# A change to a kernel

A Trainium2 kernel in raw Bass. Each change is traced through the code before it is run; then its result is given, and at the end why.

## The inputs

From the reference program:

~~~python
kernel_name = 'mk_flamingo_gated_d1_seqx_r8_2db9c7'
~~~

The reference program's inputs, by name, type and shape:

~~~text
x: float32 [4, 256, 256]
ctx_2048: float32 [4, 512, 256]
mask_BxS2_bk0: bool [4, 512]
g_xattn: float32 [1]
g_ffn: float32 [1]
L0_ffn_w1: float32 [1024, 256]
L0_ffn_w2: float32 [256, 1024]
~~~

## The kernel

This version passes the check below. Lines that stand in the diff are not repeated here, as marked.

~~~python
from contextlib import ExitStack
import concourse.bass as bass
from concourse import mybir
F32 = mybir.dt.float32
F32R = mybir.dt.float32r
BF16 = mybir.dt.bfloat16
F16 = mybir.dt.float16
I16 = mybir.dt.int16
ALU = mybir.AluOpType
ACT = mybir.ActivationFunctionType
AX = mybir.AxisListType
P = 128
BANK = 512
EPS = 1e-5
QMAX = 127.0
MASKED = 1e30
def gated_block(nc, x, ctx_in, mask, g_xattn, g_ffn, w1, w2, out):
    B, S, D = x.shape
    M = ctx_in.shape[1]
    H = w1.shape[0]
    RT = S // P
    NT = B * RT
    KD = D // P
    MT = M // P
    HT = H // P
# ... lines 26 to 31 stand in the diff
        def ps(name, shape, dt):
            return stack.enter_context(nc.psum_tensor(name, shape, dt))
        def sem(name):
            return stack.enter_context(nc.semaphore(name))
        x_sb = sb("x_sb", [P, NT, D], F32)
        c_sb = sb("c_sb", [P, B, MT, D], F32)
        w1_sb = sb("w1_sb", [P, HT, D], F32)
        w2_sb = sb("w2_sb", [P, KD, H], F32)
        mask_sb = sb("mask_sb", [B, M], mask.dtype)
        ident = sb("ident", [P, P], F32)
        ident16 = sb("ident16", [P, P], F16)
        ones = sb("ones", [P, P], F32)
        batch_row = sb("batch_row", [P, B, P], BF16)
        power = sb("power", [P, RT], F32)
        mask_bias = sb("mask_bias", [P, M], BF16)
        gate_rows = sb("gate_rows", [P, 8], F32)
        valid = sb("valid", [B, 1], F32)
        gates = sb("gates", [P, 8], F32)
        tanh_g = sb("tanh_g", [P, 2], F32)
        gate_b = sb("gate_b", [P, B], F32)
        stats1 = sb("stats1", [P, NT, 6], F32)
        mv1 = sb("mv1", [P, NT, 2], F32)
        var1 = sb("var1", [P, NT], F32)
        rstd1 = sb("rstd1", [P, NT], F32)
        xs = sb("xs", [P, NT, D], F32)
        xsT = sb("xsT", [P, KD, NT * P], F32)
        cT = sb("cT", [P, B, KD, M], F32)
        c_hi = sb("c_hi", [P, B, MT, D], F32R)
        c_lo = sb("c_lo", [P, B, MT, D], F32R)
        neg_max = sb("neg_max", [P, NT], F32)
        row_sum = sb("row_sum", [P, NT], F32)
        E = sb("E", [P, EBUF, M], F32)
        ET_hi = sb("ET_hi", [P, EBUF, MT * P], F32R)
        ET_lo = sb("ET_lo", [P, EBUF, MT * P], F32R)
        inv_sum = sb("inv_sum", [P, NT], F32)
        readout_scale = sb("readout_scale", [P, NT], F32)
        x1 = sb("x1", [P, NT, D], F32)
        stats2 = sb("stats2", [P, NT, 6], F32)
        mv2 = sb("mv2", [P, NT, 2], F32)
        var2 = sb("var2", [P, NT], F32)
        rstd2 = sb("rstd2", [P, NT], F32)
        x1c = sb("x1c", [P, NT, D], F32)
        absmax1 = sb("absmax1", [P, NT], F32)
        amax1 = sb("amax1", [P, NT], F32)
        step1 = sb("step1", [P, NT], F32)
        inv_step1 = sb("inv_step1", [P, NT], F32)
        qscale1 = sb("qscale1", [P, NT], F32)
# ... lines 79 to 85 stand in the diff
        w1q = sb("w1q", [P, HT, D], I16)
        w2q = sb("w2q", [P, KD, H], I16)
        w1T = sb("w1T", [P, KD, H], BF16)
        w2T = sb("w2T", [P, HT, D], BF16)
        h = sb("h", [P, HBUF, H], F32)
        absmax2 = sb("absmax2", [P, NT], F32)
        step2 = sb("step2", [P, NT], F32)
        qscale2 = sb("qscale2", [P, NT], F32)
        descale2 = sb("descale2", [P, NT], F32)
# ... lines 95 to 101 stand in the diff
        def halves(ap):
# ... lines 103 to 114 stand in the diff
        mask_ok = sem("mask_ok")
        valid_ok = sem("valid_ok")
        gate_rows_ok = sem("gate_rows_ok")
        gates_mm = sem("gates_mm")
        gates_ok = sem("gates_ok")
        tanh_ok = sem("tanh_ok")
        gate_b_ok = sem("gate_b_ok")
        stats1_ok = sem("stats1_ok")
        mv1_ok = sem("mv1_ok")
        var1_ok = sem("var1_ok")
        rstd1_ok = sem("rstd1_ok")
        xs_ok = sem("xs_ok")
        xs_tr = sem("xs_tr")
        xsT_ok = sem("xsT_ok")
        c_tr = sem("c_tr")
        cT_ok = sem("cT_ok")
        c_hi_ok = sem("c_hi_ok")
        c_lo_ok = sem("c_lo_ok")
        scores_mm = sem("scores_mm")
        max_ok = sem("max_ok")
        exp_ok = sem("exp_ok")
        e_tr = sem("e_tr")
        ET_hi_ok = sem("ET_hi_ok")
        ET_lo_ok = sem("ET_lo_ok")
        readout_mm = sem("readout_mm")
        inv_sum_ok = sem("inv_sum_ok")
        readout_scale_ok = sem("readout_scale_ok")
        x1_ok = sem("x1_ok")
        stats2_ok = sem("stats2_ok")
        mv2_ok = sem("mv2_ok")
        var2_ok = sem("var2_ok")
        rstd2_ok = sem("rstd2_ok")
        x1c_ok = sem("x1c_ok")
        absmax1_ok = sem("absmax1_ok")
        amax1_ok = sem("amax1_ok")
        step1_ok = sem("step1_ok")
        inv_step1_ok = sem("inv_step1_ok")
        qscale1_ok = sem("qscale1_ok")
        descale1_ok = sem("descale1_ok")
        q1_ok = sem("q1_ok")
        q1_tr = sem("q1_tr")
        q1T_ok = sem("q1T_ok")
        w_abs_ok = sem("w_abs_ok")
        w_sum_mm = sem("w_sum_mm")
        w_mean_ok = sem("w_mean_ok")
        w_inv_ok = sem("w_inv_ok")
        k2_ok = sem("k2_ok")
        wq_ok = sem("wq_ok")
        w_tr = sem("w_tr")
        wT_ok = sem("wT_ok")
        hidden_mm = sem("hidden_mm")
        gelu_ok = sem("gelu_ok")
        absmax2_ok = sem("absmax2_ok")
        step2_ok = sem("step2_ok")
        qscale2_ok = sem("qscale2_ok")
        descale2_ok = sem("descale2_ok")
        q2_ok = sem("q2_ok")
        q2_tr = sem("q2_tr")
        q2T_ok = sem("q2T_ok")
# ... lines 174 to 179 stand in the diff
                sp.dma_start(x_sb[:, RT * b:RT * b + RT, :],
                             x[b].rearrange("(p i) d -> p i d", i=RT)).then_inc(x_in[b], 16)
            def load_c(b):
                sp.dma_start(c_sb[:, b, :, :],
# ... lines 184 to 216 stand in the diff
                t = slice(RT * b, RT * b + RT)
                pool.wait_ge(mv1_ok, RT * (b + 1))
# ... lines 219 to 227 stand in the diff
            def quant1_scales(b):
                t = slice(RT * b, RT * b + RT)
                pool.wait_ge(mv2_ok, RT * (b + 1))
                pool.tensor_scalar(var2[:, t], mv2[:, t, 1], EPS, 1.0, ALU.add, ALU.mult).then_inc(var2_ok, 1)
                pool.wait_ge(var2_ok, b + 1)
                pool.tensor_tensor(rstd2[:, t], var2[:, t], power[:, :], ALU.pow).then_inc(rstd2_ok, 1)
                pool.wait_ge(rstd2_ok, b + 1)
                pool.wait_ge(absmax1_ok, b + 1)
                pool.tensor_tensor(amax1[:, t], absmax1[:, t], rstd2[:, t], ALU.mult).then_inc(amax1_ok, 1)
                pool.wait_ge(amax1_ok, b + 1)
                pool.tensor_scalar(step1[:, t], amax1[:, t], EPS, 1.0 / QMAX, ALU.max, ALU.mult)\
# ... lines 239 to 264 stand in the diff
        @block.scalar
        def _(act):
            def copy_xsT(b):
                act.wait_ge(xs_tr, b + 1)
                act.activation(xsT[:, :, RT * P * b:RT * P * (b + 1)],
                               tr[:, 0, :].rearrange("p (k r) -> p k r", k=KD), ACT.Copy).then_inc(xsT_ok, 1)
# ... lines 271 to 328 stand in the diff
            copy_q2T(NT - 1)
        @block.vector
        def _(dve):
            def ln1_stats(b):
                dve.wait_ge(x_in[b], 16)
                for t in range(RT * b, RT * b + RT):
                    dve.bn_stats(stats1[:, t, :], x_sb[:, t, :]).then_inc(stats1_ok, 1)
                for t in range(RT * b, RT * b + RT):
                    dve.wait_ge(stats1_ok, t + 1)
                    dve.bn_aggr(mv1[:, t, :], stats1[:, t, :]).then_inc(mv1_ok, 1)
            def normalise(b):
                dve.wait_ge(rstd1_ok, b + 1)
                for t in range(RT * b, RT * b + RT):
                    dve.tensor_scalar(xs[:, t, :], x_sb[:, t, :], mv1[:, t, 0:1], rstd1[:, t:t + 1],
                                      ALU.subtract, ALU.mult).then_inc(xs_ok, 1)
            def row_max(t):
                dve.wait_ge(scores_mm, t + 1)
                dve.tensor_reduce(neg_max[:, t:t + 1], big[:, t % RT, :], AX.X, ALU.max, negate=True)\
# ... lines 347 to 354 stand in the diff
                dve.reciprocal(inv_sum[:, t], row_sum[:, t]).then_inc(inv_sum_ok, 1)
                dve.wait_ge(inv_sum_ok, b + 1)
                dve.tensor_scalar(readout_scale[:, t], inv_sum[:, t], gate_b[:, b:b + 1], None, ALU.mult)\
                    .then_inc(readout_scale_ok, 1)
            def add_readout(t):
                dve.wait_ge(readout_mm, t + 1)
                if t % RT == 0:
                    dve.wait_ge(readout_scale_ok, t // RT + 1)
                dve.scalar_tensor_tensor(x1[:, t, :], po[:, t % 2, 0:D], readout_scale[:, t:t + 1], x_sb[:, t, :],
                                         ALU.mult, ALU.add).then_inc(x1_ok, 1)
            def ln2_stats(b):
                tiles = range(RT * b, RT * b + RT)
                for t in tiles:
                    dve.wait_ge(x1_ok, t + 1)
                    dve.bn_stats(stats2[:, t, :], x1[:, t, :]).then_inc(stats2_ok, 1)
                for t in tiles:
                    dve.wait_ge(stats2_ok, t + 1)
                    dve.bn_aggr(mv2[:, t, :], stats2[:, t, :]).then_inc(mv2_ok, 1)
                for t in tiles:
                    dve.wait_ge(mv2_ok, t + 1)
                    dve.tensor_scalar(x1c[:, t, :], x1[:, t, :], mv2[:, t, 0:1], None, ALU.subtract)\
                        .then_inc(x1c_ok, 1)
# ... lines 377 to 411 stand in the diff
                else:
                    dst = w2T[:, :, P * (c - 2):P * (c - 1)]
                    src = src.rearrange("p (j n) -> p j n", j=HT)
                dve.tensor_scalar(dst, src, -1.0, None, ALU.max).then_inc(wT_ok, 1)
            def hidden_absmax(t):
                dve.wait_ge(gelu_ok, t + 1)
                dve.tensor_reduce(absmax2[:, t:t + 1], h[:, t % HBUF, :], AX.X, ALU.max,
                                  apply_absolute_value=True).then_inc(absmax2_ok, 1)
                dve.wait_ge(absmax2_ok, t + 1)
                dve.tensor_scalar(step2[:, t:t + 1], absmax2[:, t:t + 1], EPS, 1.0 / QMAX, ALU.max, ALU.mult)\
                    .then_inc(step2_ok, 1)
                dve.wait_ge(step2_ok, t + 1)
                dve.reciprocal(qscale2[:, t:t + 1], step2[:, t:t + 1]).then_inc(qscale2_ok, 1)
            def quant2(t):
                dve.wait_ge(qscale2_ok, t + 1)
                if t >= HBUF:
                    dve.wait_ge(q2_tr, t - HBUF + 1)
                dve.tensor_scalar(q2[:, t % HBUF, :], h[:, t % HBUF, :], qscale2[:, t:t + 1], QMAX,
                                  ALU.mult, ALU.min).then_inc(q2_ok, 1)
            def add_ffn(t):
                dve.wait_ge(ffn_mm, t + 1)
# ... lines 433 to 469 stand in the diff
                if b == B - 1:
                    copy_wT(2)
# ... lines 472 to 488 stand in the diff
        def _(pe):
            def transpose_xs(b):
                for k in range(KD):
                    for i in range(RT):
                        t = RT * b + i
                        pe.wait_ge(xs_ok, t + 1)
                        last = pe.transpose(tr[:, 0, (k * RT + i) * P:(k * RT + i + 1) * P],
                                            xs[:, t, k * P:(k + 1) * P], ident[:, :])
                last.then_inc(xs_tr, 1)
            def transpose_ctx(b):
                pe.wait_ge(c_in[b], 16)
                if b >= 1:
                    pe.wait_ge(cT_ok, KD * b)
                for k in range(KD):
                    for j in range(MT):
                        last = pe.transpose(big[:, 2 + k, j * P:(j + 1) * P], c_sb[:, b, j, k * P:(k + 1) * P],
                                            ident[:, :])
                    last.then_inc(c_tr, 1)
# ... lines 507 to 514 stand in the diff
                    last = pe.matmul(big[:, t % RT, :], xsT[:, k, t * P:(t + 1) * P], cT[:, b, k, :],
                                     start=False, stop=(k == KD - 1))
                last.then_inc(scores_mm, 1)
# ... lines 518 to 531 stand in the diff
                for j in range(MT):
                    pe.matmul(dst, ET_hi[:, e, j * P:(j + 1) * P], c_hi[:, b, j, :], start=(j == 0), stop=False)
                    pe.matmul(dst, ET_hi[:, e, j * P:(j + 1) * P], c_lo[:, b, j, :], start=False, stop=False)
                pe.wait_ge(ET_lo_ok, t + 1)
                for j in range(MT):
                    last = pe.matmul(dst, ET_lo[:, e, j * P:(j + 1) * P], c_hi[:, b, j, :], start=False,
                                     stop=(j == MT - 1))
# ... lines 539 to 546 stand in the diff
                                            q1[:, RT * b + i, k * P:(k + 1) * P].bitcast(F16), ident16[:, :])
# ... lines 548 to 554 stand in the diff
                        src = w1q[:, 4 * c + j, k * P:(k + 1) * P] if c < 2 else w2q[:, c - 2, j * P:(j + 1) * P]
# ... lines 556 to 569 stand in the diff
                pe.wait_ge(q2_ok, t + 1)
                if t >= 2:
                    pe.wait_ge(q2T_ok, t - 1)
                dst = tr[:, (t + 1) % 2, :].bitcast(F16)
                for j in range(HT):
                    last = pe.transpose(dst[:, j * P:(j + 1) * P], q2[:, t % HBUF, j * P:(j + 1) * P].bitcast(F16),
                                        ident16[:, :])
# ... lines 577 to 648 stand in the diff
    import numpy as _np
    import concourse.bacc as _bacc
    from concourse import mybir as _mybir
    from concourse.bass_utils import run_bass_kernel_spmd as _run
    nc = _bacc.Bacc("TRN2", target_bir_lowering=False, num_devices=1)
    arrays, args = {}, []
    for name in _INS:
        a = _np.ascontiguousarray(inputs[name])
        arrays[f"in_{name}_dram"] = a
        args.append(nc.dram_tensor(f"in_{name}_dram", a.shape, _mybir.dt.from_np(a.dtype), kind="ExternalInput").ap())
    for i, (shape, dtype) in enumerate(_OUTS):
        dt = _mybir.dt.from_np(_np.dtype(dtype))
        args.append(nc.dram_tensor(f"out_{i}_dram", shape, dt, kind="ExternalOutput").ap())
    gated_block(nc, *args)
    r = _run(nc, [arrays], core_ids=[0])
    got = tuple(r.results[0][f"out_{i}_dram"] for i in range(len(_OUTS)))
    return got[0]
~~~

## The check

Each version is built for the chip and then run in the instruction-level simulator with its race detector on. The run must end, and the outputs must be finite and agree with the reference within bounds. A version can fail by a data race, a semaphore race, a deadlock, NaN or inf, wrong values, a read of memory that it has not written, or a refusal by the build. The simulator fills memory that was never written with NaN and refuses most reads of bytes that still belong to an earlier tile.

## Change 1, to the kernel above

~~~diff
--- before.py
+++ after.py
@@ -26,6 +26,7 @@
     assert RT == 2 and KD == 2 and MT == 4 and M == BANK and H == 2 * BANK and HT == 8 and B == 4
     HBUF = 4
     EBUF = 4
+    WARM = 8
     with ExitStack() as stack:
         def sb(name, shape, dt):
             return stack.enter_context(nc.sbuf_tensor(name, shape, dt))
@@ -79,7 +80,7 @@
         descale1 = sb("descale1", [P, NT], F32)
         q1 = sb("q1", [P, NT, D], I16)
         q1T = sb("q1T", [P, KD, NT, P], BF16)
-        w_abs = sb("w_abs", [P, 2], F32)
+        w_abs = sb("w_abs", [P, 4], F32)
         w_mean = sb("w_mean", [P, 2], F32)
         w_inv = sb("w_inv", [P, 2], F32)
         k2 = sb("k2", [P, 1], F32)
@@ -95,7 +96,10 @@
         q2 = sb("q2", [P, HBUF, H], I16)
         q2T = sb("q2T", [P, HBUF, H], BF16)
         y = x1c
-        w_junk = h[:, 0:2, :].rearrange("p a n -> p (a n)")
+        w_junk = h[:, 0, :]
+        w_halves = [[w1_sb[:, 4 * n:4 * n + 4, :].rearrange("p j d -> p (j d)") for n in range(2)],
+                    [w2_sb[:, n, :] for n in range(2)]]
+        warm = sb("warm", [P, BANK], BF16)
         big = ps("big", [P, 4, BANK], F32)
         tr = ps("tr", [P, 2, BANK], F32)
         po = ps("po", [P, 2, BANK], F32)
@@ -103,12 +107,15 @@
             return ap.bitcast(I16)
         x_in = [sem(f"x_in{b}") for b in range(B)]
         c_in = [sem(f"c_in{b}") for b in range(B)]
-        w1_in = sem("w1_in")
-        w2_in = sem("w2_in")
+        w_in = [sem(f"w{i + 1}_in") for i in range(2)]
         mask_in = sem("mask_in")
         g_in = sem("g_in")
         out_done = sem("out_done")
         cleared = sem("cleared")
+        warm_ok = sem("warm_ok")
+        ones_ok = sem("ones_ok")
+        bias_cleared = sem("bias_cleared")
+        gate_rows_cleared = sem("gate_rows_cleared")
         ident_ok = sem("ident_ok")
         ident16_ok = sem("ident16_ok")
         rows_ok = sem("rows_ok")
@@ -174,6 +181,14 @@
         ffn_mm = sem("ffn_mm")
         y_ok = sem("y_ok")
         block = stack.enter_context(nc.Block())
+        def e_bank(t):
+            return tr[:, 1, :] if t % RT == 0 else big[:, 0, :]
+        def q1_bank(b):
+            return tr[:, 0, :] if b + 1 < B else po[:, 1, :]
+        def w_bank(c):
+            return tr[:, 0, :] if c == 2 else big[:, 1, :]
+        def hidden_banks(t):
+            return 2 * ((t + 1) % 2)
         @block.sync
         def _(sp):
             def load_x(b):
@@ -184,33 +199,29 @@
                              ctx_in[b].rearrange("(p j) d -> p j d", j=MT)).then_inc(c_in[b], 16)
             load_x(0)
             load_c(0)
+            sp.dma_start(mask_sb[:, :], mask).then_inc(mask_in, 16)
             load_x(1)
-            sp.dma_start(w1_sb[:, :, :], w1.rearrange("(j p) d -> p j d", p=P)).then_inc(w1_in, 16)
             load_c(1)
+            sp.dma_start(w1_sb[:, :, :], w1.rearrange("(j p) d -> p j d", p=P)).then_inc(w_in[0], 16)
             load_x(2)
-            sp.dma_start(w2_sb[:, :, :], w2.rearrange("(i p) n -> p i n", p=P)).then_inc(w2_in, 16)
             load_c(2)
+            sp.dma_start(w2_sb[:, :, :], w2.rearrange("(i p) n -> p i n", p=P)).then_inc(w_in[1], 16)
             load_x(3)
             load_c(3)
-            for b in range(B):
-                sp.wait_ge(y_ok, RT * (b + 1))
-                sp.dma_start(out[b].rearrange("(p i) d -> p i d", i=RT),
-                             y[:, RT * b:RT * b + RT, :]).then_inc(out_done, 16)
-            sp.wait_ge(out_done, 16 * B)
+            for t in range(NT):
+                b, i = t // RT, t % RT
+                sp.wait_ge(y_ok, t + 1)
+                sp.dma_start(out[b].rearrange("(p i) d -> p i d", i=RT)[:, i, :], y[:, t, :]).then_inc(out_done, 16)
+            sp.wait_ge(out_done, 16 * NT)
         @block.gpsimd
         def _(pool):
             pool.memset(ident[:, :], 0.0).then_inc(cleared, 1)
-            pool.memset(mask_bias[:, :], 0.0).then_inc(cleared, 1)
-            pool.memset(batch_row[:, :, :], 0.0).then_inc(cleared, 1)
-            pool.memset(gate_rows[:, :], 0.0).then_inc(cleared, 1)
-            pool.wait_ge(cleared, 4)
-            pool.dma_start(mask_sb[:, :], mask).then_inc(mask_in, 16)
-            pool.dma_start(gate_rows[0:1, B:B + 1], g_xattn.rearrange("(a n) -> a n", a=1)).then_inc(g_in, 16)
-            pool.dma_start(gate_rows[0:1, B + 1:B + 2], g_ffn.rearrange("(a n) -> a n", a=1)).then_inc(g_in, 16)
+            pool.wait_ge(cleared, 1)
             pool.affine_select(out=ident[:, :], in_=ident[:, :], compare_op=ALU.not_equal, fill=1.0, base=0,
                                pattern=[[-1, P]], channel_multiplier=1).then_inc(ident_ok, 1)
             pool.memset(power[:, :], -0.5)
-            pool.memset(ones[:, :], 1.0)
+            pool.memset(batch_row[:, :, :], 0.0).then_inc(cleared, 1)
+            pool.wait_ge(cleared, 2)
             pool.affine_select(out=batch_row[:, :, :], in_=batch_row[:, :, :], compare_op=ALU.not_equal, fill=1.0,
                                base=0, pattern=[[-1, B], [0, P]], channel_multiplier=1).then_inc(rows_ok, 1)
             def ln1_rstd(b):
@@ -219,9 +230,7 @@
                 pool.tensor_scalar(var1[:, t], mv1[:, t, 1], EPS, float(D), ALU.add, ALU.mult).then_inc(var1_ok, 1)
                 pool.wait_ge(var1_ok, b + 1)
                 pool.tensor_tensor(rstd1[:, t], var1[:, t], power[:, :], ALU.pow).then_inc(rstd1_ok, 1)
-            def split_ctx(b):
-                pool.wait_ge(c_in[b], 16)
-                pool.tensor_copy(c_hi[:, b, :, :], c_sb[:, b, :, :]).then_inc(c_hi_ok, 1)
+            def split_c_lo(b):
                 pool.wait_ge(c_hi_ok, b + 1)
                 pool.tensor_tensor(c_lo[:, b, :, :], c_sb[:, b, :, :], c_hi[:, b, :, :].bitcast(F32),
                                    ALU.subtract).then_inc(c_lo_ok, 1)
@@ -239,26 +248,36 @@
                     .then_inc(step1_ok, 1)
                 pool.wait_ge(inv_step1_ok, b + 1)
                 pool.tensor_tensor(qscale1[:, t], inv_step1[:, t], rstd2[:, t], ALU.mult).then_inc(qscale1_ok, 1)
+            def descale_rows1(b):
+                t = slice(RT * b, RT * b + RT)
+                pool.wait_ge(step1_ok, b + 1)
                 pool.wait_ge(w_mean_ok, 1)
                 pool.tensor_scalar(descale1[:, t], step1[:, t], w_mean[:, 0:1], 1.0, ALU.mult, ALU.mult)\
                     .then_inc(descale1_ok, 1)
             ln1_rstd(0)
             pool.wait_ge(mask_in, 16)
+            pool.wait_ge(bias_cleared, 1)
             pool.tensor_scalar(mask_bias[0:B, :].rearrange("b (j p) -> b j p", j=MT),
                                mask_sb[:, :].rearrange("b (p j) -> b j p", j=MT),
                                MASKED, -MASKED, ALU.mult, ALU.add).then_inc(mask_ok, 1)
             ln1_rstd(1)
-            split_ctx(0)
+            split_c_lo(0)
             ln1_rstd(2)
-            split_ctx(1)
+            split_c_lo(1)
+            quant1_scales(0)
+            descale_rows1(0)
             ln1_rstd(3)
-            split_ctx(2)
-            quant1_scales(0)
-            split_ctx(3)
-            for b in range(1, B):
-                quant1_scales(b)
+            split_c_lo(2)
+            quant1_scales(1)
+            descale_rows1(1)
+            split_c_lo(3)
+            quant1_scales(2)
+            descale_rows1(2)
             pool.wait_ge(k2_ok, 1)
             for t in range(NT):
+                if t == 3:
+                    quant1_scales(3)
+                    descale_rows1(3)
                 pool.wait_ge(step2_ok, t + 1)
                 pool.tensor_scalar(descale2[:, t:t + 1], step2[:, t:t + 1], k2[:, :], 1.0, ALU.mult, ALU.mult)\
                     .then_inc(descale2_ok, 1)
@@ -271,58 +290,77 @@
             def copy_cT(b, k):
                 act.wait_ge(c_tr, KD * b + k + 1)
                 act.activation(cT[:, b, k, :], big[:, 2 + k, :], ACT.Copy).then_inc(cT_ok, 1)
+            def split_c_hi(b):
+                act.wait_ge(c_in[b], 16)
+                act.activation(c_hi[:, b, :, :], c_sb[:, b, :, :], ACT.Copy).then_inc(c_hi_ok, 1)
             def exp(t):
                 act.wait_ge(max_ok, t + 1)
                 if t >= EBUF:
                     act.wait_ge(e_tr, t - EBUF + 1)
                 act.activation(E[:, t % EBUF, :], big[:, t % RT, :], ACT.Exp, bias=neg_max[:, t:t + 1],
                                accum_out=row_sum[:, t:t + 1]).then_inc(exp_ok, 1)
-            def copy_ET_hi(t):
+            def split_ET_hi(t):
                 act.wait_ge(e_tr, t + 1)
                 if t >= EBUF:
                     act.wait_ge(readout_mm, t - EBUF + 1)
-                act.activation(ET_hi[:, t % EBUF, :], tr[:, (t + 1) % 2, :], ACT.Copy).then_inc(ET_hi_ok, 1)
-            def weight_abs(i, w_in, w):
-                act.wait_ge(w_in, 16)
-                act.activation(w_junk, w[:, :, :].rearrange("p a b -> p (a b)"), ACT.Abs,
-                               accum_out=w_abs[:, i:i + 1]).then_inc(w_abs_ok, 1)
+                act.activation(ET_hi[:, t % EBUF, :], e_bank(t), ACT.Copy).then_inc(ET_hi_ok, 1)
+            def weight_abs(i, half):
+                n = 2 * i + half
+                act.wait_ge(w_in[i], 16)
+                if n > 0:
+                    act.wait_ge(w_abs_ok, n)
+                act.activation(w_junk, w_halves[i][half], ACT.Abs, accum_out=w_abs[:, n:n + 1])\
+                    .then_inc(w_abs_ok, 1)
+            def copy_q1T(b):
+                act.wait_ge(q1_tr, b + 1)
+                act.activation(q1T[:, :, RT * b:RT * b + RT, :],
+                               halves(q1_bank(b))[:, 0:RT * KD * P].rearrange(
+                                   "p (k i r) -> p k i r", k=KD, i=RT), ACT.Copy).then_inc(q1T_ok, 1)
             def gelu(t):
                 act.wait_ge(hidden_mm, t + 1)
-                if t == 0:
-                    act.wait_ge(descale1_ok, 1)
-                if t % RT == 0:
-                    act.wait_ge(descale1_ok, t // RT + 1)
+                act.wait_ge(descale1_ok, t // RT + 1)
                 if t >= HBUF:
                     act.wait_ge(q2_ok, t - HBUF + 1)
-                b0 = 2 * (t % 2)
-                act.activation(h[:, t % HBUF, :], big[:, b0:b0 + 2, :].rearrange("p a n -> p (a n)"), ACT.Gelu,
+                n = hidden_banks(t)
+                act.activation(h[:, t % HBUF, :], big[:, n:n + 2, :].rearrange("p a n -> p (a n)"), ACT.Gelu,
                                scale=descale1[:, t:t + 1]).then_inc(gelu_ok, 1)
             def copy_q2T(t):
                 act.wait_ge(q2_tr, t + 1)
                 if t >= HBUF:
                     act.wait_ge(ffn_mm, t - HBUF + 1)
                 act.activation(q2T[:, t % HBUF, :], halves(tr[:, (t + 1) % 2, :]), ACT.Copy).then_inc(q2T_ok, 1)
-            copy_xsT(0)
+            act.wait_ge(gate_rows_cleared, 1)
+            act.dma_start(gate_rows[0:1, B:B + 1], g_xattn.rearrange("(a n) -> a n", a=1)).then_inc(g_in, 16)
+            act.dma_start(gate_rows[0:1, B + 1:B + 2], g_ffn.rearrange("(a n) -> a n", a=1)).then_inc(g_in, 16)
             copy_cT(0, 0)
             copy_cT(0, 1)
-            act.wait_ge(gates_ok, 1)
-            act.activation(tanh_g[:, :], gates[:, B:B + 2], ACT.Tanh).then_inc(tanh_ok, 1)
+            copy_xsT(0)
+            split_c_hi(0)
             for b in range(B):
+                if b >= 2:
+                    copy_q1T(b - 2)
                 exp(RT * b)
                 if b + 1 < B:
+                    split_c_hi(b + 1)
+                exp(RT * b + 1)
+                if b == 0:
+                    act.wait_ge(gates_ok, 1)
+                    act.activation(tanh_g[:, :], gates[:, B:B + 2], ACT.Tanh).then_inc(tanh_ok, 1)
+                split_ET_hi(RT * b)
+                split_ET_hi(RT * b + 1)
+                if b + 1 < B:
                     copy_xsT(b + 1)
-                exp(RT * b + 1)
-                if b + 1 < B:
                     copy_cT(b + 1, 0)
                     copy_cT(b + 1, 1)
-                copy_ET_hi(RT * b)
-                copy_ET_hi(RT * b + 1)
-                if b == 0:
-                    weight_abs(0, w1_in, w1_sb)
-                    act.wait_ge(w_abs_ok, 1)
-                    weight_abs(1, w2_in, w2_sb)
-            for t in range(NT):
+                if b < 2:
+                    weight_abs(b, 0)
+                    weight_abs(b, 1)
+            gelu(0)
+            copy_q1T(B - 2)
+            for t in range(1, NT):
                 gelu(t)
+                if t == 5:
+                    copy_q1T(B - 1)
                 if t >= 2:
                     copy_q2T(t - 2)
             copy_q2T(NT - 2)
@@ -347,8 +385,8 @@
                     .then_inc(max_ok, 1)
             def split_ET_lo(t):
                 dve.wait_ge(ET_hi_ok, t + 1)
-                dve.tensor_tensor(ET_lo[:, t % EBUF, :], tr[:, (t + 1) % 2, :],
-                                  ET_hi[:, t % EBUF, :].bitcast(F32), ALU.subtract).then_inc(ET_lo_ok, 1)
+                dve.tensor_tensor(ET_lo[:, t % EBUF, :], e_bank(t), ET_hi[:, t % EBUF, :].bitcast(F32),
+                                  ALU.subtract).then_inc(ET_lo_ok, 1)
             def readout_scales(b):
                 t = slice(RT * b, RT * b + RT)
                 dve.wait_ge(exp_ok, RT * (b + 1))
@@ -377,35 +415,28 @@
                 dve.wait_ge(x1c_ok, RT * (b + 1))
                 dve.tensor_reduce(absmax1[:, RT * b:RT * b + RT], x1c[:, RT * b:RT * b + RT, :], AX.X, ALU.max,
                                   apply_absolute_value=True).then_inc(absmax1_ok, 1)
-            def quant1(b):
+            def invert_step1(b):
                 t = slice(RT * b, RT * b + RT)
                 dve.wait_ge(step1_ok, b + 1)
                 dve.reciprocal(inv_step1[:, t], step1[:, t]).then_inc(inv_step1_ok, 1)
+            def quant1(b):
                 dve.wait_ge(qscale1_ok, b + 1)
                 for t in range(RT * b, RT * b + RT):
                     dve.tensor_scalar(q1[:, t, :], x1c[:, t, :], qscale1[:, t:t + 1], QMAX, ALU.mult, ALU.min)\
                         .then_inc(q1_ok, 1)
-            def copy_q1T(b):
-                dve.wait_ge(q1_tr, b + 1)
-                bank = 1 if b + 1 < B else 0
-                dve.tensor_copy(q1T[:, :, RT * b:RT * b + RT, :],
-                                halves(tr[:, bank, :])[:, 0:RT * KD * P].rearrange(
-                                    "p (k i r) -> p k i r", k=KD, i=RT)).then_inc(q1T_ok, 1)
-            def weight_means():
-                dve.wait_ge(w_sum_mm, 1)
-                dve.tensor_scalar(w_mean[:, :], tr[:, 1, 0:2], 1.0 / (H * D), EPS, ALU.mult, ALU.max)\
+            def weight_mean(i):
+                dve.wait_ge(w_sum_mm, i + 1)
+                dve.tensor_scalar(w_mean[:, i:i + 1], tr[:, 1, 0:1], 1.0 / (H * D), EPS, ALU.mult, ALU.max)\
                     .then_inc(w_mean_ok, 1)
-                dve.wait_ge(w_mean_ok, 1)
-                dve.reciprocal(w_inv[:, :], w_mean[:, :]).then_inc(w_inv_ok, 1)
-                dve.wait_ge(tanh_ok, 1)
-                dve.tensor_tensor(k2[:, :], w_mean[:, 1:2], tanh_g[:, 1:2], ALU.mult).then_inc(k2_ok, 1)
-                dve.wait_ge(w_inv_ok, 1)
+                dve.wait_ge(w_mean_ok, i + 1)
+                dve.reciprocal(w_inv[:, i:i + 1], w_mean[:, i:i + 1]).then_inc(w_inv_ok, 1)
             def quant_weight(i, wq, w):
+                dve.wait_ge(w_inv_ok, i + 1)
                 dve.tensor_scalar(wq[:, :, :], w[:, :, :], w_inv[:, i:i + 1], 1.0, ALU.mult, ALU.min)\
                     .then_inc(wq_ok, 1)
             def copy_wT(c):
                 dve.wait_ge(w_tr, c + 1)
-                src = halves((po[:, 1, :], po[:, 1, :], big[:, 2, :], big[:, 3, :])[c])
+                src = halves(w_bank(c))
                 if c < 2:
                     dst = w1T[:, :, 4 * P * c:4 * P * (c + 1)]
                     src = src.rearrange("p (k n) -> p k n", k=KD)
@@ -433,37 +464,52 @@
                 dve.wait_ge(descale2_ok, t + 1)
                 dve.scalar_tensor_tensor(y[:, t, :], po[:, t % 2, 0:D], descale2[:, t:t + 1], x1[:, t, :],
                                          ALU.mult, ALU.add).then_inc(y_ok, 1)
+            dve.memset(warm[:, :], 0.0).then_inc(warm_ok, 1)
+            dve.memset(gate_rows[:, :], 0.0).then_inc(gate_rows_cleared, 1)
+            dve.memset(mask_bias[:, :], 0.0).then_inc(bias_cleared, 1)
+            dve.memset(ones[:, :], 1.0).then_inc(ones_ok, 1)
             ln1_stats(0)
             dve.wait_ge(ident_ok, 1)
             dve.tensor_copy(ident16[:, :], ident[:, :]).then_inc(ident16_ok, 1)
             normalise(0)
+            ln1_stats(1)
             dve.wait_ge(mask_in, 16)
             dve.tensor_reduce(valid[:, :], mask_sb[:, :], AX.X, ALU.max).then_inc(valid_ok, 1)
             dve.wait_ge(valid_ok, 1)
+            dve.wait_ge(gate_rows_cleared, 1)
             dve.tensor_scalar(gate_rows[0:B, 0:B], ident[0:B, 0:B], valid[:, :], None, ALU.mult)\
                 .then_inc(gate_rows_ok, 1)
-            ln1_stats(1)
-            dve.wait_ge(gates_mm, 1)
-            dve.tensor_copy(gates[:, :], tr[:, 1, 0:8]).then_inc(gates_ok, 1)
             normalise(1)
-            dve.wait_ge(tanh_ok, 1)
-            dve.tensor_scalar(gate_b[:, :], gates[:, 0:B], tanh_g[:, 0:1], None, ALU.mult).then_inc(gate_b_ok, 1)
             for b in range(B):
+                if b >= 1:
+                    ln2_stats(b - 1)
                 row_max(RT * b)
-                row_max(RT * b + 1)
                 if b + 2 < B:
                     ln1_stats(b + 2)
-                    normalise(b + 2)
-                if b >= 1:
-                    quant1(b - 1)
+                if 1 <= b < 3:
+                    weight_mean(b - 1)
+                row_max(RT * b + 1)
+                if b == 0:
+                    dve.wait_ge(gates_mm, 1)
+                    dve.tensor_copy(gates[:, :], tr[:, 1, 0:8]).then_inc(gates_ok, 1)
                 if b == 1:
                     quant_weight(0, w1q, w1_sb)
                 if b == 2:
                     quant_weight(1, w2q, w2_sb)
+                    dve.tensor_tensor(k2[:, :], w_mean[:, 1:2], tanh_g[:, 1:2], ALU.mult).then_inc(k2_ok, 1)
+                if b >= 1:
+                    invert_step1(b - 1)
+                if b + 2 < B:
+                    normalise(b + 2)
                 if b == 0:
+                    dve.wait_ge(tanh_ok, 1)
+                    dve.tensor_scalar(gate_b[:, :], gates[:, 0:B], tanh_g[:, 0:1], None, ALU.mult)\
+                        .then_inc(gate_b_ok, 1)
                     dve.wait_ge(gate_b_ok, 1)
                 readout_scales(b)
                 split_ET_lo(RT * b)
+                if b >= 1:
+                    quant1(b - 1)
                 split_ET_lo(RT * b + 1)
                 if 1 <= b < B - 1:
                     copy_wT(b - 1)
@@ -472,17 +518,15 @@
                     copy_wT(3)
                 add_readout(RT * b)
                 add_readout(RT * b + 1)
-                if b == 0:
-                    weight_means()
-                if b >= 1:
-                    copy_q1T(b - 1)
-                ln2_stats(b)
-            quant1(B - 1)
-            copy_q1T(B - 1)
             for t in range(NT + 2):
                 if t < NT:
                     hidden_absmax(t)
                     quant2(t)
+                if t == 1:
+                    ln2_stats(B - 1)
+                if t == 2:
+                    invert_step1(B - 1)
+                    quant1(B - 1)
                 if t >= 2:
                     add_ffn(t - 2)
         @block.tensor
@@ -507,8 +551,12 @@
             def scores(t):
                 b = t // RT
                 pe.wait_ge(xsT_ok, b + 1)
-                if t >= RT:
-                    pe.wait_ge(exp_ok, t - RT + 1)
+                if t % RT == 0 and t >= RT:
+                    pe.wait_ge(ET_lo_ok, t)
+                if t % RT == 1 and 2 <= b:
+                    pe.wait_ge(wT_ok, b - 1)
+                elif t % RT == 1 and b == 1:
+                    pe.wait_ge(exp_ok, t - 1)
                 pe.matmul(big[:, t % RT, :], batch_row[:, b, :], mask_bias[:, :], start=True, stop=False)
                 for k in range(KD):
                     pe.wait_ge(cT_ok, KD * b + k + 1)
@@ -518,14 +566,15 @@
             def transpose_E(t):
                 pe.wait_ge(exp_ok, t + 1)
                 for j in range(MT):
-                    last = pe.transpose(tr[:, (t + 1) % 2, j * P:(j + 1) * P], E[:, t % EBUF, j * P:(j + 1) * P],
+                    last = pe.transpose(e_bank(t)[:, j * P:(j + 1) * P], E[:, t % EBUF, j * P:(j + 1) * P],
                                         ident[:, :])
                 last.then_inc(e_tr, 1)
             def readout(t):
                 b, e = t // RT, t % EBUF
                 pe.wait_ge(ET_hi_ok, t + 1)
-                pe.wait_ge(c_hi_ok, b + 1)
-                pe.wait_ge(c_lo_ok, b + 1)
+                if t % RT == 0:
+                    pe.wait_ge(c_hi_ok, b + 1)
+                    pe.wait_ge(c_lo_ok, b + 1)
                 if t >= 2:
                     pe.wait_ge(x1_ok, t - 1)
                 dst = po[:, t % 2, 0:D]
@@ -539,8 +588,7 @@
                 last.then_inc(readout_mm, 1)
             def transpose_q1(b):
                 pe.wait_ge(q1_ok, RT * (b + 1))
-                bank = 1 if b + 1 < B else 0
-                dst = tr[:, bank, :].bitcast(F16)
+                dst = q1_bank(b).bitcast(F16)
                 for k in range(KD):
                     for i in range(RT):
                         last = pe.transpose(dst[:, (k * RT + i) * P:(k * RT + i + 1) * P],
@@ -548,7 +596,7 @@
                 last.then_inc(q1_tr, 1)
             def transpose_w(c):
                 pe.wait_ge(wq_ok, 1 if c < 2 else 2)
-                dst = (po[:, 1, :], po[:, 1, :], big[:, 2, :], big[:, 3, :])[c].bitcast(F16)
+                dst = w_bank(c).bitcast(F16)
                 n = 0
                 for k in range(KD if c < 2 else 1):
                     for j in range(4 if c < 2 else HT):
@@ -556,14 +604,21 @@
                         last = pe.transpose(dst[:, n * P:(n + 1) * P], src.bitcast(F16), ident16[:, :])
                         n += 1
                 last.then_inc(w_tr, 1)
+            def sum_weight_abs(i):
+                pe.wait_ge(w_abs_ok, 2 * (i + 1))
+                pe.wait_ge(ET_lo_ok, RT * i + 1)
+                for half in range(2):
+                    last = pe.matmul(tr[:, 1, 0:1], ones[:, :], w_abs[:, 2 * i + half:2 * i + half + 1],
+                                     start=(half == 0), stop=(half == 1))
+                last.then_inc(w_sum_mm, 1)
             def hidden(t):
-                b = t // RT
+                b, bank = t // RT, hidden_banks(t)
                 pe.wait_ge(q1T_ok, b + 1)
                 if t >= 2:
                     pe.wait_ge(gelu_ok, t - 1)
                 for k in range(KD):
                     for n in range(2):
-                        last = pe.matmul(big[:, 2 * (t % 2) + n, :], q1T[:, k, t, :],
+                        last = pe.matmul(big[:, bank + n, :], q1T[:, k, t, :],
                                          w1T[:, k, n * BANK:(n + 1) * BANK], start=(k == 0), stop=(k == KD - 1))
                 last.then_inc(hidden_mm, 1)
             def transpose_q2(t):
@@ -577,72 +632,75 @@
                 last.then_inc(q2_tr, 1)
             def ffn_out(t):
                 pe.wait_ge(q2T_ok, t + 1)
-                pe.wait_ge(y_ok if t >= 2 else x1_ok, t - 1 if t >= 2 else NT - 1 + t)
+                if t >= 2:
+                    pe.wait_ge(y_ok, t - 1)
                 for j in range(HT):
                     last = pe.matmul(po[:, t % 2, 0:D], q2T[:, t % HBUF, j * P:(j + 1) * P], w2T[:, j, :],
                                      start=(j == 0), stop=(j == HT - 1))
                 last.then_inc(ffn_mm, 1)
+            pe.wait_ge(warm_ok, 1)
+            for _ in range(WARM):
+                pe.matmul(po[:, 1, :], warm[:, 0:P], warm[:, :], start=True, stop=True)
             pe.wait_ge(ident_ok, 1)
             transpose_ctx(0)
             transpose_xs(0)
-            pe.wait_ge(gate_rows_ok, 1)
-            pe.wait_ge(g_in, 32)
             pe.wait_ge(rows_ok, 1)
-            pe.matmul(tr[:, 1, 0:8], ones[:, :], gate_rows[:, :], start=True, stop=True).then_inc(gates_mm, 1)
             pe.wait_ge(mask_ok, 1)
             pe.wait_ge(ident16_ok, 1)
             for b in range(B):
                 scores(RT * b)
                 scores(RT * b + 1)
+                if b == 0:
+                    pe.wait_ge(gate_rows_ok, 1)
+                    pe.wait_ge(g_in, 32)
+                    pe.wait_ge(ones_ok, 1)
+                    pe.matmul(tr[:, 1, 0:8], ones[:, :], gate_rows[:, :], start=True, stop=True)\
+                        .then_inc(gates_mm, 1)
+                    pe.wait_ge(xsT_ok, 1)
+                if b >= 2:
+                    pe.wait_ge(q1T_ok, b - 1)
                 if b + 1 < B:
-                    if b >= 1:
-                        pe.wait_ge(ET_lo_ok, RT * b)
-                    else:
-                        pe.wait_ge(xsT_ok, 1)
                     transpose_xs(b + 1)
                     transpose_ctx(b + 1)
+                else:
+                    pe.wait_ge(wT_ok, 2)
+                    hidden(0)
+                    transpose_w(2)
                 if b == 0:
                     pe.wait_ge(gates_ok, 1)
-                elif b == 1:
-                    pe.wait_ge(w_mean_ok, 1)
-                else:
-                    pe.wait_ge(q1T_ok, b - 1)
+                elif b < 3:
+                    pe.wait_ge(w_mean_ok, b)
                 transpose_E(RT * b)
-                pe.wait_ge(xsT_ok, min(b + 2, B))
-                if b == B - 1:
-                    pe.wait_ge(ET_lo_ok, RT * b)
                 transpose_E(RT * b + 1)
-                if 1 <= b < B - 1:
-                    pe.wait_ge(x1_ok, RT * b)
-                    transpose_w(b - 1)
-                if b == B - 1:
-                    transpose_w(2)
-                    transpose_w(3)
+                if b >= 1:
+                    transpose_w(b - 1 if b + 1 < B else 3)
                 readout(RT * b)
-                if 1 <= b < B - 1:
-                    pe.wait_ge(wT_ok, b)
                 readout(RT * b + 1)
-                if b == 0:
-                    pe.wait_ge(w_abs_ok, 2)
-                    pe.wait_ge(ET_lo_ok, 1)
-                    pe.matmul(tr[:, 1, 0:2], ones[:, :], w_abs[:, :], start=True, stop=True).then_inc(w_sum_mm, 1)
-                else:
-                    pe.wait_ge(ET_lo_ok, RT * b + 1)
+                if b < 2:
+                    sum_weight_abs(b)
+                if b >= 1:
+                    if b + 1 < B:
+                        pe.wait_ge(xsT_ok, b + 2)
+                    else:
+                        pe.wait_ge(wT_ok, 4)
                     transpose_q1(b - 1)
-            pe.wait_ge(wT_ok, 4)
-            hidden(0)
+            pe.wait_ge(ET_lo_ok, NT)
             hidden(1)
-            pe.wait_ge(ET_lo_ok, NT)
-            transpose_q1(B - 1)
+            hidden(2)
             for t in range(NT):
+                if t == 1:
+                    pe.wait_ge(q1T_ok, B - 1)
+                transpose_q2(t)
+                if t + 3 < NT:
+                    if t == 3:
+                        pe.wait_ge(y_ok, 2)
+                        transpose_q1(B - 1)
+                    hidden(t + 3)
                 if t == 0:
-                    pe.wait_ge(q1T_ok, B - 1)
-                if t == 1:
-                    pe.wait_ge(q1T_ok, B)
-                transpose_q2(t)
-                if t + 2 < NT:
-                    hidden(t + 2)
-                ffn_out(t)
+                    pe.wait_ge(x1_ok, NT)
+                if t >= 1:
+                    ffn_out(t - 1)
+            ffn_out(NT - 1)
 _INS = ['x', 'ctx_2048', 'mask_BxS2_bk0', 'g_xattn', 'g_ffn', 'L0_ffn_w1', 'L0_ffn_w2']
 _OUTS = [((4, 256, 256), 'float32')]
 def kernel(**inputs):
~~~

### Trace

1. Hunks in order.
   - WARM=8 and a new SBUF tensor `warm` (1024 B). `w_abs` goes to 4 columns. `w_junk` becomes `h[:, 0, :]`, with `w_halves` as its inputs.
   - `w_in[2]`, `warm_ok`, `ones_ok`, `bias_cleared` and `gate_rows_cleared` are new.
   - Bank helpers: `e_bank` (even tr1, odd big0), `q1_bank` (tr0, last po1), `w_bank` (c==2 tr0, else big1), `hidden_banks` (even t: 2,3; odd t: 0,1).
   - SP takes the mask load and stores per tile.
   - Pool loses the c_hi copy, three memsets and the DMAs; `descale_rows1` is split out.
   - ACT gains `split_c_hi`, `copy_q1T`, halved weight sums and the gate DMAs.
   - DVE gains memsets, per-weight means and `invert_step1`, and is reordered.
   - PE gains warm matmuls and `sum_weight_abs`, and is reordered.

2. Space, in bytes per partition, since it is tight. Through `k2`: x_sb 8192, c_sb 16384, w1/w2 16384, mask_sb at most 2048 for a 4-byte dtype, constants and gates 3428, LN1 320, xs/xsT 16384, cT/c_hi/c_lo 49152, E/ET 24576, x1/x1c 16384, small statistics 640, q1/q1T 8192, w_abs to k2 36. That is 162120. Adding w1q/w2q/w1T/w2T 16384, h 16384, 128, q2/q2T 16384 and warm 1024 gives 212424. The Trainium skill's SBUF page puts usable space at about 208 KiB, so about 212,800. It fits by about 400; rounding the small tensors to 32 B costs 184 and still fits. Coarser padding is unseen, a small residual risk.

3. Initial fills. `gate_rows` is memset by DVE; ACT waits `gate_rows_cleared` before its DMAs into columns 4 and 5, and DVE waits it before writing columns 0:4. The bytes are disjoint, and PE waits `gate_rows_ok`, `g_in` 32 and `ones_ok`. Pool waits `bias_cleared` and `mask_in` before writing `mask_bias`. `warm` is awaited by `warm_ok`. Is `power` ordered before the pow? The memset carries no increment, but it precedes the `batch_row` memset on Pool, which does. Pool's own wait on `cleared` 2 follows that memset's increment, so it covers the `power` memset too.

4. tr0 through the batches. xs(0), copied under xsT_ok 1; PE waits it before xs(1). xs(2) follows scores(2), which waited xsT_ok 2. Then `pe.wait_ge(xsT_ok, b + 2)` = 3 precedes q1(0). At b=2, q1T_ok 1 precedes xs(3), and xsT_ok 4 precedes q1(1). At b=3, q1T_ok 2 precedes transpose_w(2), wT_ok 4 precedes q1(2), and q1T_ok 3 precedes transpose_q2(1). Each reuse has its wait.

5. tr1: gates, then gates_ok 1, then E(0). The weight sum waits `ET_lo_ok` 1; w_mean_ok 1 precedes E(2); sum 1 waits ET_lo_ok 3; w_mean_ok 2 precedes E(4). E(6) is covered by scores(6)'s `ET_lo_ok` 6, and transpose_q2(0) by `ET_lo_ok` NT.

6. big0: scores(0), then E(1) under exp_ok 2. scores(2) waits `ET_lo_ok` 2, which covers both readers, since the DVE split follows ET_hi_ok. Middle trip: scores(4) waits 4. Last: hidden(1) waits 8.
   big1: scores(3) waits exp_ok 2; transpose_w(0) follows E(3)'s exp_ok 4; scores(5) waits wT_ok 1; scores(7) wT_ok 2; transpose_w(3) follows exp_ok 8; hidden(1) follows wT_ok 4. Row maxima finish before their exps through `max_ok`, so DVE and ACT do not meet in a bank.

7. big2/3: transpose_ctx(b) waits cT_ok 2b; hidden(0) comes after scores(6), which waited cT_ok 8. hidden(2) waits gelu_ok 1.
   po1: warm matmuls precede readout(1) on PE. ffn_out(1) follows x1_ok 8. At t=3, `pe.wait_ge(y_ok, 2)` clears po1 before q1(3); hidden(6) waits q1T_ok 4 before ffn_out(3) reuses it. This was the tightest reuse, and it is ordered.

8. Could the middle deadlock? At b=1 DVE runs ln2_stats(0), row_max(2), ln1_stats(3), weight_mean(0). The latter needs PE's sum 0, placed before scores(2), and ACT's weight halves, placed before exp(2). Then row_max(3), quant_weight(0), invert_step1(0): Pool, after split_c_lo(1) (c_hi_ok 2 comes between exp(0) and exp(1)), supplies step1. Pool's descale_rows1(0) needs w_mean_ok 1, already behind DVE. ln1_rstd(3) needs mv1_ok 8, also done, so normalise(3) advances. No cycle.

9. b=3: ACT copy_q1T(1) needs q1(1), issued at the end of b=2. PE does hidden(0) after wT_ok 2, and transpose_w(2) after wq_ok 2; E(6) and E(7) need exps on ACT, which do not need gelu. DVE quant1(2) needs Pool's batch-2 scales, after c_hi_ok 4. copy_wT(2) and (3) come before add_readout(6), while PE issues transpose_w(3) before readout(6). That pairing advances.

10. Tail. DVE t=2: absmax(2) raises step2_ok to 3; Pool does descale2(2), then quant1_scales(3), whose mv2_ok 8 and absmax1_ok 4 come from DVE t=1. invert_step1(3) and quant1(3) follow, then add_ffn(0), fed by ffn_out(0) at PE t=1. DVE t=3 gives y_ok 2 using ffn_out(1) from PE t=2. PE t=3 then issues q1(3); ACT copies it after gelu(5), whose hidden(5) was issued at PE t=2. hidden(6) follows, then gelu(6) with descale1_ok 4 from Pool. copy_q2T(3) comes after copy_q1T(3), and transpose_q2(3) was issued earlier. hidden(7) is issued at t=4, and the later trips only drain.

11. Buffer reuse. y(t) overwrites x1c after `add_ffn` has waited `ffn_mm` t+1, and PE had waited `q1_ok` for that tile before ffn_out(t), so that wait also covers DVE's quant1 read. h slot 0 as junk: each half waits `w_abs_ok` n; gelu(0) comes after hidden_mm, downstream of PE's w_abs_ok 4. ET slot 0 at t=4 waits readout_mm 1 on ACT, and ET_lo follows ET_hi_ok 5. E slots wait e_tr. Each store reads only its tile, after y_ok t+1; out_done counts 8 times 16.

12. Operands and values. `copy_q1T` on ACT reads I16 from PSUM, which the PSUM page allows for any dtype, and writes BF16 to SBUF; both views are [P,2,2,128]. c_hi by ACT in F32R feeds c_lo, which reads c_sb with c_in ordered through ACT. The halves are 1024 wide, matching the junk. The means add two N=1 matmuls, first with start, second accumulating: the same sum. k2 reads w_mean column 1 after w_mean_ok 2, and tanh_g after the b=0 wait. Step 1's ACT DMAs are plain copies, legal on that queue.

13. Weighing. Every new bank sharing traced has a closing wait, and no cycle appeared. The riskiest new access is q1(3) into po1 among the ffn outputs, closed by `pe.wait_ge(y_ok, 2)` and hidden(6)'s `q1T_ok` wait. Residual doubt lies in the space margin of about 400 bytes and unseen lines. The forecast is a pass.

Verdict before the run: it passes the check (chance of passing: 80 in 100).

### Result

The version passed the check.

## Why change 1 passed

A near version failed with a data race:

~~~text
PsumBankConflict: PSUM bank conflict (core 0): DVE READ(big) and the earlier PE WRITE(big) both use PSUM bank 1, partitions 0-31, and nothing orders them: the earlier instruction is PE instruction #233 and engine DVE is only synchronized with PE instructions through #225.
Prior Instruction I-999 :  PE Matmult out=[dt.float16@big_set+1920:[[4096, 128], [1, 128]]] in=[dt.float16@ident16_set:[[128, 128], [1, 128]], dt.float16@w2q_set+896:[[2048, 128], [1, 128]]] start_tensor_calc=True stop_tensor_calc=True is_transpose=True tile_size=(128, 128) tile_position=(0, 0)  update:S[w_tr]++1
[cut]
~~~

From that version to this one:

~~~diff
--- before.py
+++ after.py
@@ -187,5 +187,5 @@
             return tr[:, 0, :] if b + 1 < B else po[:, 1, :]
         def w_bank(c):
-            return tr[:, 0, :] if c == 3 else big[:, 1, :]
+            return tr[:, 0, :] if c == 2 else big[:, 1, :]
         def hidden_banks(t):
             return 2 * ((t + 1) % 2)
@@ -666,5 +666,5 @@
                     pe.wait_ge(wT_ok, 2)
                     hidden(0)
-                    transpose_w(3)
+                    transpose_w(2)
                 if b == 0:
                     pe.wait_ge(gates_ok, 1)
@@ -674,5 +674,5 @@
                 transpose_E(RT * b + 1)
                 if b >= 1:
-                    transpose_w(b - 1)
+                    transpose_w(b - 1 if b + 1 < B else 3)
                 readout(RT * b)
                 readout(RT * b + 1)
~~~

The rule comes from the code. `copy_wT(c)` waits `dve.wait_ge(w_tr, c + 1)`, a bare count, so it means "transpose c is done" only if PE issues the weight transposes in the order 0, 1, 2, 3.

The easiest place to break this is b = 3, where two transposes go out around E(6) and E(7). Here `transpose_w(2)` comes first into tr bank 0, and `transpose_w(b - 1 if b + 1 < B else 3)` sends 3 later into big bank 1. Counts 3 and 4 therefore match c = 2 and 3.

The near version issued 3 first, and its `transpose_w(b - 1)` then issued 2, into big bank 1. Transpose 3 raised `w_tr` to 3, which let `copy_wT(2)` read big bank 1 while transpose 2 was still unordered with it.

The message fits. Its writer reads w2q at +896, which is row 0, j = 7, hence c = 2. It writes big at +1920 = 1024 + 7·128 fp16, hence bank 1, and it raises `w_tr`. It is PE #233, and DVE is synchronized through #225. Instructions #226 to #233 are eight, the size of one weight transpose. #225 is likely the last transpose of E(7), which `split_ET_lo(7)` had already awaited.

On a chip. No chip run of this version is shown, and a pass in the simulator leaves that open.

The trace in hindsight. The forecast was right. Steps 4 and 6 decided the bank reuse: `q1T_ok` 2 before transpose 2 in tr0, exp_ok 8 before transpose 3 in big1, and `wT_ok` 4 afterwards.

The risk that the near version exposes was not closed. Step 9 puts `copy_wT(2)` and `copy_wT(3)` before `add_readout(6)` and asks only whether the pairing advances. It never matches the `w_tr` counts 3 and 4 to the issue order of the transposes. Step 13 names q1(3) in po1 as riskiest; its waits do hold.

The sum in step 2 recounts to 212424, with about 400 left, and the pass settles that the build accepts the allocation. The pass also settles the doubt over unseen lines for the simulator only.

To carry over. When a change reorders producers that share one counting semaphore, or moves their banks, match each count the consumer awaits to the producer that raises it and to the bank then read, not only to the bank's previous user.
